# A change to a kernel

A Trainium2 kernel in Tile for eight cores. Each change is traced through the code before it is run; then its result is given, and at the end why.

## The reference

~~~python
import numpy as np
import jax
import jax.numpy as jnp
def _softmax(x, axis=-1):
    return jax.nn.softmax(x, axis=axis)
def _gelu(x):
    return jax.nn.gelu(x, approximate=True)
def _silu(x):
    return jax.nn.silu(x)
def _sigmoid(x):
    return jax.nn.sigmoid(x)
def _layernorm(x, axis=-1, eps=1e-05):
    m = jnp.mean(x, axis=axis, keepdims=True)
    v = jnp.var(x, axis=axis, keepdims=True)
    return (x - m) / jnp.sqrt(v + eps)
def _scatter_add(tgt, idx, src, axis=0):
    return tgt.at[idx].add(src)
def _segment_sum(src, seg, n):
    return jax.ops.segment_sum(src, seg, n)
kernel_name = 'mk_cond_seq_d1_seqx_r2_1c16f7'
def setup_float32(seed: int=0):
    np.random.seed(seed)
    _w = jnp.asarray
    def _rec_inputs():
        import jax
        import jax.numpy as jnp
        _rk = jax.random.key(0)
        x = 7.22e-05 + 1 * jax.random.normal(jax.random.fold_in(_rk, 1), (16, 512, 512), jnp.float32)
        _lenS = 512 - jax.random.randint(jax.random.fold_in(_rk, 7), (16,), 0, max(1, 512 // 4) + 1, jnp.int32)
        _lenS2 = 512 - jax.random.randint(jax.random.fold_in(_rk, 8), (16,), 0, max(1, 512 // 4) + 1, jnp.int32)
        condB_gatescore = jax.random.uniform(jax.random.fold_in(_rk, 11), (16,), jnp.float32, 0.0, 0.581427)
        return (x, condB_gatescore)
    x, condB_gatescore = _rec_inputs()
    def _L0_cond_setup():
        import jax, jax.numpy as jnp
        import numpy as np
        D_MODEL = 512
        N_HEADS = 16
        D_HEAD = D_MODEL // N_HEADS
        D_FF = 2048
        EPS = 1e-05
        def layernorm(x, gamma, beta):
            mu = jnp.mean(x, axis=-1, keepdims=True)
            var = jnp.var(x, axis=-1, keepdims=True)
            return (x - mu) * jax.lax.rsqrt(var + EPS) * gamma + beta
        key = jax.random.key(0)
        ks = jax.random.split(key, 16)
        B, T = (4, 1024)
        s = 1.0 / np.sqrt(D_MODEL)
        sf = 1.0 / np.sqrt(D_FF)
        return {'x': jax.random.normal(ks[0], (B, T, D_MODEL), jnp.float32), 'gate_score': jax.random.uniform(ks[1], (B,), jnp.float32), 'Wq': jax.random.normal(ks[2], (D_MODEL, D_MODEL), jnp.float32) * s, 'bq': jnp.zeros((D_MODEL,), jnp.float32), 'Wk': jax.random.normal(ks[3], (D_MODEL, D_MODEL), jnp.float32) * s, 'bk': jnp.zeros((D_MODEL,), jnp.float32), 'Wv': jax.random.normal(ks[4], (D_MODEL, D_MODEL), jnp.float32) * s, 'bv': jnp.zeros((D_MODEL,), jnp.float32), 'Wo': jax.random.normal(ks[5], (D_MODEL, D_MODEL), jnp.float32) * s, 'bo': jnp.zeros((D_MODEL,), jnp.float32), 'W1': jax.random.normal(ks[6], (D_MODEL, D_FF), jnp.float32) * s, 'b1': jnp.zeros((D_FF,), jnp.float32), 'W2': jax.random.normal(ks[7], (D_FF, D_MODEL), jnp.float32) * sf, 'b2': jnp.zeros((D_MODEL,), jnp.float32), 'gamma1': jnp.ones((D_MODEL,), jnp.float32), 'beta1': jnp.zeros((D_MODEL,), jnp.float32), 'gamma2': jnp.ones((D_MODEL,), jnp.float32), 'beta2': jnp.zeros((D_MODEL,), jnp.float32)}
    _L0_cond_all = _L0_cond_setup()
    _L0_cond_in = {k: v for k, v in _L0_cond_all.items() if k in ('Wq', 'bq', 'Wk', 'bk', 'Wv', 'bv', 'Wo', 'bo', 'W1', 'b1', 'W2', 'b2', 'gamma1', 'beta1', 'gamma2', 'beta2')}
    del _L0_cond_all
    return {'x': x, 'condB_gatescore': condB_gatescore, 'L0_cond_Wq': _L0_cond_in['Wq'], 'L0_cond_bq': _L0_cond_in['bq'], 'L0_cond_Wk': _L0_cond_in['Wk'], 'L0_cond_bk': _L0_cond_in['bk'], 'L0_cond_Wv': _L0_cond_in['Wv'], 'L0_cond_bv': _L0_cond_in['bv'], 'L0_cond_Wo': _L0_cond_in['Wo'], 'L0_cond_bo': _L0_cond_in['bo'], 'L0_cond_W1': _L0_cond_in['W1'], 'L0_cond_b1': _L0_cond_in['b1'], 'L0_cond_W2': _L0_cond_in['W2'], 'L0_cond_b2': _L0_cond_in['b2'], 'L0_cond_gamma1': _L0_cond_in['gamma1'], 'L0_cond_beta1': _L0_cond_in['beta1'], 'L0_cond_gamma2': _L0_cond_in['gamma2'], 'L0_cond_beta2': _L0_cond_in['beta2']}
def reference_float32(x, condB_gatescore, L0_cond_Wq, L0_cond_bq, L0_cond_Wk, L0_cond_bk, L0_cond_Wv, L0_cond_bv, L0_cond_Wo, L0_cond_bo, L0_cond_W1, L0_cond_b1, L0_cond_W2, L0_cond_b2, L0_cond_gamma1, L0_cond_beta1, L0_cond_gamma2, L0_cond_beta2):
    import jax
    import jax.numpy as jnp
    def _L0_cond_ref(x, gate_score, Wq, bq, Wk, bk, Wv, bv, Wo, bo, W1, b1, W2, b2, gamma1, beta1, gamma2, beta2):
        import jax, jax.numpy as jnp
        import numpy as np
        D_MODEL = 512
        N_HEADS = 16
        D_HEAD = D_MODEL // N_HEADS
        D_FF = 2048
        EPS = 1e-05
        def layernorm(x, gamma, beta):
            mu = jnp.mean(x, axis=-1, keepdims=True)
            var = jnp.var(x, axis=-1, keepdims=True)
            return (x - mu) * jax.lax.rsqrt(var + EPS) * gamma + beta
        B, T, C = x.shape
        h = layernorm(x, gamma1, beta1)
        Q = (h @ Wq + bq).reshape(B, T, N_HEADS, D_HEAD).transpose(0, 2, 1, 3)
        K = (h @ Wk + bk).reshape(B, T, N_HEADS, D_HEAD).transpose(0, 2, 1, 3)
        V = (h @ Wv + bv).reshape(B, T, N_HEADS, D_HEAD).transpose(0, 2, 1, 3)
        scores = jnp.einsum('bhqd,bhkd->bhqk', Q, K) / np.sqrt(D_HEAD)
        causal = jnp.tril(jnp.ones((T, T), dtype=bool))
        scores = jnp.where(causal, scores, -jnp.inf)
        attn = jax.nn.softmax(scores, axis=-1)
        ctx = jnp.einsum('bhqk,bhkd->bhqd', attn, V)
        ctx = ctx.transpose(0, 2, 1, 3).reshape(B, T, C)
        attn_out = ctx @ Wo + bo
        x1 = x + attn_out
        h2 = layernorm(x1, gamma2, beta2)
        ff = jax.nn.gelu(h2 @ W1 + b1, approximate=False) @ W2 + b2
        x2 = x1 + ff
        g = gate_score[:, None, None]
        return x + g * (x2 - x)
    x = _L0_cond_ref(x, condB_gatescore, L0_cond_Wq, L0_cond_bq, L0_cond_Wk, L0_cond_bk, L0_cond_Wv, L0_cond_bv, L0_cond_Wo, L0_cond_bo, L0_cond_W1, L0_cond_b1, L0_cond_W2, L0_cond_b2, L0_cond_gamma1, L0_cond_beta1, L0_cond_gamma2, L0_cond_beta2)
    return x
_drawn_inputs = setup_float32
def setup_float32(seed=0):
    import zlib
    import numpy as np
    out = dict(_drawn_inputs(seed))
    spreads = {'L0_cond_bq': (0.0, 0.8),
     'L0_cond_bk': (0.0, 0.8),
     'L0_cond_bv': (0.0, 0.1),
     'L0_cond_bo': (0.0, 0.1),
     'L0_cond_b1': (0.0, 0.336),
     'L0_cond_b2': (0.0, 0.1),
     'L0_cond_gamma1': (1.0, 0.6),
     'L0_cond_beta1': (0.0, 0.1),
     'L0_cond_gamma2': (1.0, 0.2),
     'L0_cond_beta2': (0.0, 0.341)}
    factors = {}
    for name, (base, spread) in spreads.items():
        noise = np.random.default_rng([zlib.crc32(name.encode()), seed]).standard_normal(out[name].shape)
        drawn = base * np.exp(spread * noise) if base else spread * noise
        out[name] = jnp.asarray(drawn.astype(out[name].dtype))
    for name, factor in factors.items():
        out[name] = (out[name] * factor).astype(out[name].dtype)
    return out
def setup_inputs():
    return {k: jnp.asarray(v).astype(jnp.bfloat16) for k, v in setup_float32(0).items()}
def reference(**inputs):
    out = reference_float32(**{k: v.astype(jnp.float32) for k, v in inputs.items()})
    return jax.tree.map(lambda v: v.astype(jnp.bfloat16), out)
~~~

## The kernel

This version passes the check below.

~~~python
from concourse import mybir
import concourse.bass as bass
import concourse.tile as tile
from concourse.masks import make_identity
from concourse.libnrt import PhysicalAddress, get_dma_mask_from_physical, logical_to_physical_core_id
BF = mybir.dt.bfloat16
F32 = mybir.dt.float32
I32 = mybir.dt.int32
ALU = mybir.AluOpType
ACT = mybir.ActivationFunctionType
AX = mybir.AxisListType
P = 128
T = 512
C = 512
H = 16
DH = 32
FF = 2048
NB = 2
NT = 4
KC = 4
KF = 16
EPS = 1e-5
SCALE = 1.0 / (32.0 ** 0.5)
BOUND = 60.0
SPLIT = 6
OFF = (0, 512, 896, 1152)
WID = (512, 384, 256, 128)
def input_shard_spec():
    ax = ("core_a", "core_b", "hbm")
    return {"x": (ax, None, None), "condB_gatescore": (ax,)}
def kernel(tc, ins, outs):
    nc = tc.nc
    W = {k[len("L0_cond_"):]: v for k, v in ins.items() if k.startswith("L0_cond_")}
    x_in, g_in = ins["x"], ins["condB_gatescore"]
    out = outs[0]
    with (
        tc.sbuf_pool(name="const", bufs=1) as cp,
        tc.sbuf_pool(name="wts", bufs=1) as wp,
        tc.sbuf_pool(name="act", bufs=1) as ap_,
        tc.sbuf_pool(name="work", bufs=2) as wk,
        tc.sbuf_pool(name="small", bufs=4) as sm,
        tc.psum_pool(name="ps_m", bufs=3) as ps_m,
        tc.psum_pool(name="ps_c", bufs=1) as ps_c,
    ):
        at_cm = tc.sbuf_pool(name="attn", bufs=1)
        at = at_cm.__enter__()
        ps_s_cm = tc.psum_pool(name="ps_s", bufs=2)
        ps_s = ps_s_cm.__enter__()
        order = tc.manual_schedule(engines={mybir.EngineType.PE, mybir.EngineType.Pool,
                                         mybir.EngineType.DVE, mybir.EngineType.Activation})
        order.__enter__()
        xs = [[ap_.tile([P, C], BF, name=f"x{b}{i}") for i in range(NT)] for b in range(NB)]
        for i in range(NT):
            nc.sync.dma_start(out=xs[0][i][:], in_=x_in[0, i * P:(i + 1) * P, :])
        rows = {}
        def load_vecs(names, eng):
            n = sum(c for _, c in names)
            vec = cp.tile([n, P], BF, name=f"vec{names[0][0]}")
            colv = cp.tile([P, n], F32, name=f"col{names[0][0]}")
            r0 = 0
            for nme, c in names:
                eng.dma_start(out=vec[r0:r0 + c, :], in_=W[nme].rearrange("(r p) -> r p", p=P))
                rows[nme] = (colv, r0)
                r0 += c
            def to_cols():
                pt = ps_m.tile([P, 512], BF, name="pm")
                nc.tensor.transpose(pt[:, 0:n], vec[:], ident[0:n, 0:n])
                nc.vector.tensor_copy(colv[:], pt[:, 0:n])
            return to_cols
        epsc = cp.tile([P, 1], F32, name="epsc")
        nc.vector.memset(epsc[:], EPS)
        dm = cp.tile([P, 1], F32, name="dm")
        nc.scalar.activation(dm[:], epsc[:], ACT.Sqrt)
        cols1 = load_vecs((("gamma1", 4), ("beta1", 4)), nc.gpsimd)
        gate = cp.tile([P, NB], BF, name="gate")
        nc.gpsimd.dma_start(out=gate[:], in_=g_in[:].partition_broadcast(P))
        def load_w(nme, kc, n, eng):
            t = (at if nme in ("Wq", "Wk", "Wv") else wp).tile([P, kc, n], BF, name=f"w_{nme}")
            eng.dma_start(out=t[:], in_=W[nme].rearrange("(k p) n -> p k n", p=P))
            return t
        bvb = cp.tile([P, C], BF, name="bvb")
        Wv = load_w("Wv", KC, C, nc.sync)
        nc.sync.dma_start(out=bvb[:], in_=W["bv"][:].partition_broadcast(P))
        colsq = load_vecs((("bq", 4), ("bk", 4)), nc.sync)
        Wq = load_w("Wq", KC, C, nc.sync)
        Wk = load_w("Wk", KC, C, nc.sync)
        for i in range(NT):
            nc.sync.dma_start(out=xs[1][i][:], in_=x_in[1, i * P:(i + 1) * P, :])
        bob = cp.tile([P, C], BF, name="bob")
        nc.sync.dma_start(out=bob[:], in_=W["bo"][:].partition_broadcast(P))
        b2b = cp.tile([P, C], BF, name="b2b")
        nc.sync.dma_start(out=b2b[:], in_=W["b2"][:].partition_broadcast(P))
        cols2 = load_vecs((("gamma2", 4), ("beta2", 4), ("b1", 16)), nc.sync)
        Wo = load_w("Wo", KC, C, nc.sync)
        W1 = load_w("W1", KC, FF, nc.sync)
        W2 = load_w("W2", KF, C, nc.sync)
        ident = cp.tile([P, P], BF, name="ident")
        make_identity(nc, ident[:])
        nhalf = cp.tile([P, 1], F32, name="nhalf")
        nc.vector.memset(nhalf[:], -0.5)
        sel = cp.tile([P, 4], BF, name="sel")
        nc.vector.memset(sel[:], 0.0)
        for hh in range(4):
            nc.vector.memset(sel[32 * hh:32 * hh + 32, hh:hh + 1], 1.0)
        ones16 = cp.tile([H, P], BF, name="ones16")
        nc.vector.memset(ones16[:], 1.0)
        def col(nme, k):
            t, r0 = rows[nme]
            return t[:, r0 + k:r0 + k + 1]
        gf = cp.tile([P, NB], F32, name="gf")
        omg = cp.tile([P, NB], F32, name="omg")
        QT = [at.tile([P, KC, T], BF, name=f"QT{b}") for b in range(NB)]
        KT = [at.tile([P, KC, T], BF, name=f"KT{b}") for b in range(NB)]
        V = [at.tile([P, NT, H, DH + 1], BF, name=f"V{b}") for b in range(NB)]
        ctx = [at.tile([P, NT, H, DH], BF, name=f"ctx{b}") for b in range(NB)]
        for b in range(NB):
            nc.gpsimd.memset(V[b][:, :, :, DH:DH + 1], 1.0)
        def ln_stats(src, on_act=False):
            st = sm.tile([P, 6], F32, name="bn_st")
            nc.vector.bn_stats(st[:], src)
            mv = sm.tile([P, 2], F32, name="bn_mv")
            nc.vector.bn_aggr(mv[:], st[:])
            ve = sm.tile([P, 1], F32, name="bn_ve")
            rs = sm.tile([P, 1], F32, name="bn_rs")
            if on_act:
                nc.scalar.activation(ve[:], mv[:, 1:2], ACT.Sqrt, bias=epsc[:])
            else:
                nc.gpsimd.tensor_scalar(ve[:], mv[:, 1:2], EPS, None, ALU.add)
                nc.gpsimd.tensor_tensor(rs[:], ve[:], nhalf[:], ALU.pow)
            def norm(dst):
                if on_act:
                    nc.vector.reciprocal(rs[:], ve[:])
                nc.vector.tensor_scalar(dst, src, mv[:, 0:1], rs[:], ALU.subtract, ALU.mult)
            return norm
        def transpose_chunks(srcs, gname, bname, dst):
            def mk(k):
                def f():
                    p = ps_m.tile([P, 512], BF, name="pm")
                    for i in range(NT):
                        nc.tensor.transpose(p[:, i * P:(i + 1) * P], srcs[i][:, k * P:(k + 1) * P], ident[:])
                    nc.vector.tensor_scalar(dst[:, k, :], p[:], col(gname, k), col(bname, k), ALU.mult, ALU.add)
                return f
            return [mk(k) for k in range(KC)]
        bad_i = [None] * NB
        def qkv_chunks(b):
            st = {}
            st["norms"] = []
            st["xn"] = []
            def ln_st(i):
                st["norms"].append(ln_stats(xs[b][i][:], on_act=(b == 0)))
            def ln_nm(i):
                t = wk.tile([P, C], BF, name="xn", bufs=5)
                st["norms"][i](t[:])
                st["xn"].append(t)
                if b == 1 and i == NT - 1:
                    st["hT"] = wk.tile([P, KC, T], BF, name="hT", bufs=2)
                    st["tr"] = transpose_chunks(st["xn"], "gamma1", "beta1", st["hT"])
            def tr_tile(i):
                if i == 0:
                    st["hT"] = wk.tile([P, KC, T], BF, name="hT", bufs=2)
                dst = st["hT"]
                pd = ps_m.tile([P, 512], BF, name="pm")
                pa_ = ps_s.tile([P, 2, 512], F32, name="s")
                pa = pa_[:, 0, 0:256].bitcast(BF)
                src = [pd[:, 0:P]] + [pa[:, k * P:(k + 1) * P] for k in range(3)]
                for k in range(KC):
                    nc.tensor.transpose(src[k], st["xn"][i][:, k * P:(k + 1) * P], ident[:])
                for k in range(KC):
                    d = dst[:, k, i * P:(i + 1) * P]
                    if k:
                        nc.scalar.activation(d, src[k], ACT.Identity, bias=col("beta1", k), scale=col("gamma1", k))
                    else:
                        nc.vector.tensor_scalar(d, src[k], col("gamma1", k), col("beta1", k), ALU.mult, ALU.add)
            pend = []
            def sel_mm():
                which, g, sq = pend.pop(0)
                nrm = st["nrm"]
                for i in range(NT):
                    nc.tensor.matmul(nrm[:, i, which, 4 * g:4 * g + 4], lhsT=sq[:, i * P:(i + 1) * P], rhs=sel[:],
                                     start=True, stop=True)
            def qk(which, g):
                if which == 0 and g == 0:
                    st["nrm"] = ps_m.tile([P, NT, 2, H], F32, name="pm")
                Wm, bn, dst = ((Wq, "bq", QT[b]), (Wk, "bk", KT[b]))[which]
                hT = st["hT"]
                p = ps_m.tile([P, 512], F32, name="pm")
                for k in range(KC):
                    nc.tensor.matmul(p[:], lhsT=Wm[:, k, g * P:(g + 1) * P], rhs=hT[:, k, :],
                                     start=(k == 0), stop=(k == KC - 1))
                    yield
                if b == 0:
                    nc.scalar.activation(dst[:, g, :], p[:], ACT.Identity, bias=col(bn, g))
                else:
                    nc.vector.tensor_scalar(dst[:, g, :], p[:], col(bn, g), None, ALU.add)
                sq = at.tile([P, T], BF, name="sq", bufs=3)
                nc.vector.tensor_tensor(sq[:], dst[:, g, :], dst[:, g, :], ALU.mult)
                if len(pend) == 2:
                    sel_mm()
                pend.append((which, g, sq))
            def check1():
                while pend:
                    sel_mm()
                nmx = sm.tile([P, 2, H], BF, name="nmx")
                nc.vector.tensor_reduce(nmx[:], st["nrm"][:].rearrange("p i w h -> p w h i"), AX.X, ALU.max)
                st["nmx"] = nmx
            def check2():
                pt = ps_m.tile([P, 2, P], BF, name="pm")
                for w in range(2):
                    nc.tensor.transpose(pt[0:H, w, :], st["nmx"][:, w, :], ident[:])
                nmax = sm.tile([H, 2], F32, name="nmax")
                nc.vector.tensor_reduce(nmax[:], pt[0:H], AX.X, ALU.max)
                prod = sm.tile([H, 1], F32, name="nprod")
                nc.vector.tensor_tensor(prod[:], nmax[:, 0:1], nmax[:, 1:2], ALU.mult)
                bad = sm.tile([H, 1], BF, name="nbad")
                nc.vector.tensor_scalar(bad[:], prod[:], (BOUND / SCALE) ** 2, None, ALU.is_gt)
                st["bad"] = bad
            def check3():
                pc = ps_m.tile([P, 512], F32, name="pm")
                nc.tensor.matmul(pc[:, 0:1], lhsT=ones16[:], rhs=st["bad"][:], start=True, stop=True)
                bi = cp.tile([1, 1], I32, name=f"bad{b}")
                nc.vector.tensor_scalar(bi[:], pc[0:1, 0:1], 0.5, None, ALU.is_gt)
                bad_i[b] = bi
            def v(i):
                hT = st["hT"]
                p = ps_m.tile([P, 512], F32, name="pm")
                for k in range(KC):
                    nc.tensor.matmul(p[:], lhsT=hT[:, k, i * P:(i + 1) * P], rhs=Wv[:, k, :],
                                     start=(k == 0), stop=(k == KC - 1))
                    yield
                nc.vector.tensor_tensor(V[b][:, i, :, 0:DH], p[:].rearrange("p (h d) -> p h d", h=H),
                                        bvb[:].rearrange("p (h d) -> p h d", h=H), ALU.add)
            def each(fn, n=NT):
                return [(lambda i=i: fn(i)) for i in range(n)]
            return dict(st=each(ln_st), nm=each(ln_nm), trt=each(tr_tile), tr=each(lambda k: st["tr"][k]()), v=each(v),
                        qk=[(lambda w=w, g=g: qk(w, g)) for w in range(2) for g in range(4)],
                        ck=[check1, check2, check3])
        last_exp = [None]
        mask_q = []
        def flush_masks():
            while mask_q:
                mask_q.pop(0)()
        def after(inst, prev, why):
            tc.add_manual_dep(inst.ins, prev.ins.name,
                              mybir.DependencyInfo(mybir.DependencyClass.NoSync, mybir.DependencyReason.SCHED_ONLY),
                              reason=why)
        def attn_ops(b):
            pts = {}
            def score(p_, unit):
                g, pr = divmod(p_, 2)
                if unit[0] == 0:
                    pts[p_] = at.tile([P, 2, 1280], BF, name="pT", bufs=3)
                pt_ = pts[p_]
                s = ps_s.tile([P, 2, 512], F32, name="s")
                o0 = OFF[unit[0]]
                w = sum(WID[j] for j in unit)
                for j in unit:
                    for hh in range(2):
                        q = 32 * (2 * pr + hh)
                        o = OFF[j] - o0
                        nc.tensor.matmul(s[:, hh, o:o + WID[j]],
                                         lhsT=KT[b][q:q + 32, g, j * P:(j + 1) * P],
                                         rhs=QT[b][q:q + 32, g, j * P:T],
                                         start=True, stop=True)
                e = nc.scalar.activation(pt_[:, :, o0:o0 + w], s[:, :, 0:w], ACT.Exp, scale=SCALE)
                last_exp[0] = e
                def masks():
                    for j in unit:
                        blk = pt_[:, :, OFF[j]:OFF[j] + P]
                        nc.gpsimd.affine_select(out=blk, in_=blk, compare_op=ALU.is_ge, fill=0.0, base=0,
                                                pattern=[[0, 2], [1, P]], channel_multiplier=-1)
                mask_q.append(masks)
            def av(p_):
                g, pr = divmod(p_, 2)
                pt_ = pts.pop(p_)
                c = ps_c.tile([P, NT, 2, DH + 1], F32, name="c")
                h0 = 4 * g + 2 * pr
                for i in range(NT):
                    for hh in range(2):
                        for j in range(i + 1):
                            o = OFF[j] + (i - j) * P
                            nc.tensor.matmul(c[:, i, hh, :], lhsT=pt_[:, hh, o:o + P], rhs=V[b][:, j, h0 + hh, :],
                                             start=(j == 0), stop=(j == i))
                r = sm.tile([P, NT, 2, 1], F32, name="rl")
                nc.vector.reciprocal(r[:], c[:, :, :, DH:DH + 1])
                nc.vector.tensor_tensor(ctx[b][:, :, h0:h0 + 2, :], c[:, :, :, 0:DH],
                                        r[:].broadcast_to([P, NT, 2, DH]), ALU.mult)
            return score, av
        def exact_block(b, qk, g, hh, i):
            q, kw = 32 * hh, (i + 1) * P
            s = ps_m.tile([P, 512], F32, name="pm")
            nc.tensor.matmul(s[:, 0:kw], lhsT=qk[q:q + 32, 0, i * P:(i + 1) * P], rhs=qk[q:q + 32, 1, 0:kw],
                             start=True, stop=True)
            sb = at.tile([P, 512], F32, name="ex_s", bufs=1)
            nc.vector.tensor_scalar(sb[:, 0:kw], s[:, 0:kw], SCALE, None, ALU.mult)
            nc.gpsimd.affine_select(out=sb[:, i * P:kw], in_=sb[:, i * P:kw], compare_op=ALU.is_ge,
                                    fill=-1.0e38, base=0, pattern=[[-1, P]], channel_multiplier=1)
            m = sm.tile([P, 1], F32, name="ex_m")
            nc.vector.tensor_reduce(m[:], sb[:, 0:kw], AX.X, ALU.max)
            nc.vector.tensor_scalar(sb[:, 0:kw], sb[:, 0:kw], m[:], -1.0e4, ALU.subtract, ALU.max)
            pe = at.tile([P, 512], BF, name="ex_p", bufs=1)
            nc.scalar.activation(pe[:, 0:kw], sb[:, 0:kw], ACT.Exp)
            pt = ps_m.tile([P, 512], BF, name="pm")
            for j in range(i + 1):
                nc.tensor.transpose(pt[:, j * P:(j + 1) * P], pe[:, j * P:(j + 1) * P], ident[:])
            pts = at.tile([P, 512], BF, name="ex_t", bufs=1)
            nc.vector.tensor_copy(pts[:, 0:kw], pt[:, 0:kw])
            c = ps_m.tile([P, 512], F32, name="pm")
            for j in range(i + 1):
                nc.tensor.matmul(c[:, 0:DH + 1], lhsT=pts[:, j * P:(j + 1) * P],
                                 rhs=V[b][:, j, bass.ds(4 * g + hh, 1), :].rearrange("p a d -> p (a d)"),
                                 start=(j == 0), stop=(j == i))
            r = sm.tile([P, 1], F32, name="ex_r")
            nc.vector.reciprocal(r[:], c[:, DH:DH + 1])
            nc.vector.tensor_scalar(ctx[b][:, i, bass.ds(4 * g + hh, 1), :].rearrange("p a d -> p (a d)"),
                                    c[:, 0:DH], r[:], None, ALU.mult)
        def exact_attn(b):
            rv = nc.values_load(bad_i[b][:], min_val=0, max_val=1)
            with tc.If(rv > 0, preferred_fallthrough_block=False):
                with tc.For_i(0, 4, 1) as g:
                    qk = at.tile([P, 2, T], BF, name="ex_qk", bufs=1)
                    nc.vector.tensor_copy(qk[:, 0:1, :], QT[b][:, bass.ds(g, 1), :])
                    nc.vector.tensor_copy(qk[:, 1:2, :], KT[b][:, bass.ds(g, 1), :])
                    for hh in range(4):
                        for i in range(NT):
                            exact_block(b, qk, g, hh, i)
        rr = {}
        h2T = {}
        def oproj_chunks(b):
            st = {"xn": []}
            def init():
                st["cT"] = wk.tile([P, KC, T], BF, name="cT", bufs=1)
            def p_gates():
                nc.gpsimd.tensor_copy(gf[:], gate[:])
                nc.gpsimd.tensor_scalar(omg[:], gf[:], -1.0, 1.0, ALU.mult, ALU.add)
            def p_gb():
                gb = wk.tile([P, C], F32, name="gb", bufs=1)
                nc.gpsimd.tensor_scalar(gb[:], b2b[:], gf[:, b:b + 1], None, ALU.mult)
                st["gb"] = gb
            def p_xb(i):
                xb = wk.tile([P, C], F32, name="xb", bufs=4)
                nc.gpsimd.tensor_tensor(xb[:], xs[b][i][:], bob[:], ALU.add)
                st.setdefault("xb", []).append(xb)
            def p_mul(i):
                r_ = wk.tile([P, C], F32, name="rr", bufs=8)
                nc.gpsimd.tensor_scalar(r_[:], xs[b][i][:], omg[:, b:b + 1], None, ALU.mult)
                rr[b, i] = r_
            def p_add(i):
                nc.gpsimd.tensor_tensor(rr[b, i][:], rr[b, i][:], st["gb"][:], ALU.add)
            def each(fn):
                return [(lambda i=i: fn(i)) for i in range(NT)]
            prep = dict(gates=p_gates, gb=[p_gb], xb=each(p_xb), mul=each(p_mul), add=each(p_add))
            def tr(i):
                p = ps_m.tile([P, 512], BF, name="pm")
                src = ctx[b][:, i].rearrange("p h d -> p (h d)")
                for k in range(KC):
                    nc.tensor.transpose(p[:, k * P:(k + 1) * P], src[:, k * P:(k + 1) * P], ident[:])
                d = st["cT"][:, :, i * P:(i + 1) * P]
                if b == 0 and i % 2:
                    nc.scalar.copy(d, p[:].rearrange("p (k t) -> p k t", k=KC))
                else:
                    nc.vector.tensor_copy(d, p[:].rearrange("p (k t) -> p k t", k=KC))
            def mm(i):
                xb = st["xb"][i]
                p = ps_m.tile([P, 512], F32, name="pm")
                for k in range(KC):
                    nc.tensor.matmul(p[:], lhsT=st["cT"][:, k, i * P:(i + 1) * P], rhs=Wo[:, k, :],
                                     start=(k == 0), stop=(k == KC - 1))
                    yield
                t = wk.tile([P, C], F32, name="x1", bufs=8)
                nc.vector.tensor_tensor(t[:], p[:], xb[:], ALU.add)
                st.setdefault("x1", []).append(t)
                st.setdefault("norms", []).append(ln_stats(t[:]))
                if i > 0:
                    norm(i - 1)
            def norm(i):
                n = wk.tile([P, C], BF, name="xn", bufs=5)
                st["norms"][i](n[:])
                st["xn"].append(n)
            def ln2_end():
                norm(NT - 1)
                h2T[b] = wk.tile([P, KC, T], BF, name="hT", bufs=2)
                st["tr"] = transpose_chunks(st["xn"], "gamma2", "beta2", h2T[b])
            def resid():
                for i in range(NT):
                    nc.vector.scalar_tensor_tensor(rr[b, i][:], st["x1"][i][:], gf[:, b:b + 1], rr[b, i][:],
                                                   ALU.mult, ALU.add)
            trs = [(lambda i=i: tr(i)) for i in range(NT)]
            mms = [(lambda i=i: mm(i)) for i in range(NT)]
            t2 = [(lambda k=k: st["tr"][k]()) for k in range(KC)]
            return init, prep, trs, mms + [ln2_end], t2, resid
        gT = {0: [], 1: []}
        bulks = []
        ps_f = [None]
        def ff1_chunk(b, f, bulk):
            if f % 4 == 0:
                gT[b].append(wk.tile([P, 4, T], BF, name="gT", bufs=6))
            gt = gT[b][f // 4]
            if bulk:
                p = ps_m.tile([P, 512], F32, name="pm")[:]
            else:
                p = ps_f[0].tile([P, 512], F32, name="f")[:]
            for k in range(KC):
                nc.tensor.matmul(p, lhsT=W1[:, k, f * P:(f + 1) * P], rhs=h2T[b][:, k, :],
                                 start=(k == 0), stop=(k == KC - 1))
                yield
            if bulk:
                nc.vector.tensor_scalar(gt[:, f % 4, :], p, col("b1", f), None, ALU.add)
                if f % 4 == 3:
                    bulks.append(gt)
            else:
                e = nc.scalar.activation(gt[:, f % 4, :], p, ACT.Gelu, bias=col("b1", f))
                after(e, last_exp[0], "act table order")
        osb = {}
        def ff2_chunk(b, i):
            o = xs[b][i]
            p = ps_m.tile([P, 512], F32, name="pm")
            for f in range(KF):
                nc.tensor.matmul(p[:], lhsT=gT[b][f // 4][:, f % 4, i * P:(i + 1) * P], rhs=W2[:, f, :],
                                 start=(f == 0), stop=(f == KF - 1))
            nc.vector.scalar_tensor_tensor(o[:], p[:], gf[:, b:b + 1], rr[b, i][:], ALU.mult, ALU.add)
            osb[b, i, 0, C] = o
        def ff2_part(b, i, c0, n):
            o = ap_.tile([P, n], BF, name=f"o{b}{i}{c0}")
            p = ps_m.tile([P, 512], F32, name="pm")
            cs = slice(c0, c0 + n)
            for f in range(KF):
                nc.tensor.matmul(p[:, 0:n], lhsT=gT[b][f // 4][:, f % 4, i * P:(i + 1) * P], rhs=W2[:, f, cs],
                                 start=(f == 0), stop=(f == KF - 1))
            nc.vector.scalar_tensor_tensor(o[:], p[:, 0:n], gf[:, b:b + 1], rr[b, i][:, cs], ALU.mult, ALU.add)
            osb[b, i, c0, n] = o
        def run(fn):
            g_ = fn()
            if g_ is not None:
                for _ in g_:
                    pass
        def stream(fns):
            for fn in fns:
                g_ = fn()
                if g_ is not None:
                    yield from g_
                else:
                    yield
        def pump(st_, n):
            for _ in range(n):
                next(st_, None)
        q0, q1 = qkv_chunks(0), qkv_chunks(1)
        init0, prep0, tr0, mm0, t20, resid0 = oproj_chunks(0)
        init1, prep1, tr1, mm1, t21, resid1 = oproj_chunks(1)
        ops = [attn_ops(b) for b in range(NB)]
        def score(n, unit):
            if n < 16:
                ops[n // 8][0](n % 8, unit)
        def av(n):
            if n >= 0:
                ops[n // 8][1](n % 8)
        def vx(n):
            flush_masks()
            score(n, (2, 3))
            score(n + 1, (0,))
        def vy(n):
            flush_masks()
            score(n + 1, (1,))
            av(n - 1)
        zt = at.tile([P, T], BF, name="sq", bufs=3)
        nc.vector.memset(zt[:], 0.0)
        warm = ps_c.tile([P, NT, 2, DH + 1], F32, name="c")
        def warmup(n):
            for _ in range(n):
                nc.tensor.matmul(warm[:].rearrange("p a b d -> p (a b d)")[:, 0:128], lhsT=zt[:, 0:P],
                                 rhs=zt[:, 0:128], start=True, stop=True)
        warmup(30)
        st_, nm_, tt_, v_ = q0["st"], q0["nm"], q0["trt"], q0["v"]
        st_[0]()
        st_[1]()
        cols1()
        nm_[0]()
        st_[2]()
        nm_[1]()
        tt_[0]()
        warmup(8)
        st_[3]()
        nm_[2]()
        tt_[1]()
        warmup(6)
        nm_[3]()
        run(v_[0])
        tt_[2]()
        tt_[3]()
        run(v_[1])
        colsq()
        prep0["gates"]()
        for f_ in prep0["mul"]:
            f_()
        nc.scalar.activation(dm[:], epsc[:], ACT.Exp)
        ln1 = q1["st"] + q1["nm"]
        xb0 = prep0["xb"]
        for i, f in enumerate(q0["qk"]):
            run(f)
            ln1.pop(0)()
            if i > 3:
                xb0.pop(0)()
        run(v_[2])
        run(v_[3])
        cols2()
        ck, v_ = q1["ck"], q1["v"]
        dense = stream(q1["qk"] + v_)
        pool_work = prep0["gb"] + prep0["add"]
        xb1 = prep1["xb"]
        def bg(lst):
            if lst:
                lst.pop(0)()
        score(0, (0,))
        score(0, (1,))
        q0["ck"][0]()
        for f_ in q1["tr"]:
            f_()
        q0["ck"][1]()
        pump(dense, 3)
        for n in range(7):
            vx(n)
            pump(dense, 3)
            if n == 0:
                q0["ck"][2]()
            if n == 6:
                q1["ck"][0]()
            vy(n)
            if n == 6:
                q1["ck"][1]()
            pump(dense, 3 if n == 6 else 2)
            if n == 6:
                q1["ck"][2]()
            bg(pool_work)
        for n in (7, 8):
            vx(n)
            pump(dense, 2)
            vy(n)
            pump(dense, 2 if n == 7 else 100)
        vx(9)
        exact_attn(0)
        init0()
        tr0[0]()
        tr0[1]()
        vy(9)
        tr0[2]()
        tr0[3]()
        for n in (10, 11):
            vx(n)
            run(mm0[2 * n - 20])
            vy(n)
            run(mm0[2 * n - 19])
        mm0[4]()
        vx(12)
        vy(12)
        bg(xb1)
        NBULK = 8
        f1 = stream(t20 + [(lambda f=f: ff1_chunk(0, f, True)) for f in range(NBULK)])
        vx(13)
        pump(f1, 4)
        vy(13)
        pump(f1, 3)
        bg(xb1)
        for n in (14, 15):
            vx(n)
            pump(f1, 3)
            vy(n)
            pump(f1, 3)
            bg(xb1)
        av(15)
        ps_s_cm.__exit__(None, None, None)
        ps_f_cm = tc.psum_pool(name="ps_f", bufs=4, reuse_waits="tile")
        ps_f[0] = ps_f_cm.__enter__()
        pump(f1, 100)
        for gt in bulks:
            e = nc.scalar.activation(gt[:], gt[:], ACT.Gelu)
            after(e, last_exp[0], "act table order")
        nf = [NBULK]
        def f1_next():
            f = nf[0]
            nf[0] += 1
            run(lambda: ff1_chunk(0, f, False))
        f1_next()
        exact_attn(1)
        init1()
        for i in range(NT):
            tr1[i]()
            if i % 2:
                f1_next()
        while xb1:
            bg(xb1)
        for i in range(NT):
            run(mm1[i])
            f1_next()
        mm1[4]()
        for f_ in prep1["gb"] + [w for pr_ in zip(prep1["mul"], prep1["add"]) for w in pr_]:
            f_()
        while nf[0] < KF:
            f1_next()
        resid0()
        ff2_chunk(0, 0)
        for c_ in t21:
            c_()
        for i in range(1, 4):
            ff2_chunk(0, i)
        resid1()
        for f in range(KF):
            run(lambda f=f: ff1_chunk(1, f, False))
        for i in range(NT - 2):
            ff2_chunk(1, i)
        for i in (NT - 2, NT - 1):
            for c0 in (0, 256):
                ff2_part(1, i, c0, 256)
        order.__exit__(None, None, None)
        ps_f_cm.__exit__(None, None, None)
        at_cm.__exit__(None, None, None)
        ev_cm = tc.sbuf_pool(name="every", bufs=1, reuse_waits="tile")
        evp = ev_cm.__enter__()
        keys = list(osb)
        ALL, NEAR, FAR = range(1, 8), range(1, 4), range(4, 8)
        steps = [(k, rs) for k in keys for rs in ((NEAR, FAR) if k in keys[-SPLIT:] else (ALL,))]
        every = [evp.tile([P, len(rs), k[3]], BF, name="ev%d%d%d%d" % (k[:3] + (rs[0],))) for k, rs in steps]
        outv = out.rearrange("(r b) (i p) c -> b i p r c", b=NB, p=P)
        with tc.collective(replica_groups=[list(range(8))], shared_outs=[e[:] for e in every],
                           sems=len(steps)) as cc:
            for arm in tc.SwitchCoreId([mybir.EngineType.Pool, mybir.EngineType.SP], n=128):
                rank = arm.logical % 8
                base = arm.logical - rank
                tgt = logical_to_physical_core_id(base, arm.node_id_4, trn_type="TRN2")
                if rank == 0:
                    def count(r):
                        src = logical_to_physical_core_id(base + r, arm.node_id_4, trn_type="TRN2")
                        return bin(get_dma_mask_from_physical(src, tgt)).count("1")
                    cc.wait_entry_barrier(synchronizes=[])
                    for n, (k, rs) in enumerate(steps):
                        cs = slice(k[2], k[2] + k[3])
                        lo, hi = rs[0], rs[-1] + 1
                        if lo == 1:
                            nc.sync.dma_start(out=outv[k[0], k[1], :, 0, cs], in_=osb[k][:])
                        cc.wait_inc(cc.sems[n], sum(count(r) for r in rs), acquire=[every[n][:]])
                        nc.sync.dma_start(out=outv[k[0], k[1], :, lo:hi, cs], in_=every[n][:])
                else:
                    pa = PhysicalAddress.from_phys(tgt)
                    mask = get_dma_mask_from_physical(arm.pa.phys, tgt)
                    for n, (k, rs) in enumerate(steps):
                        if rank in rs:
                            cc.remote_dma(every[n][:, rank - rs[0], :], osb[k][:], remote_sem=cc.sems[n], pid=pa.pnc,
                                          routing_id=pa.rid, dma_engine_mask=mask)
        ev_cm.__exit__(None, None, None)
~~~

## The check

Each version is built for the chip and then run in the instruction-level simulator with its race detector on. The run must end, and the outputs must be finite and agree with the reference within bounds. A version can fail by a data race, a semaphore race, a deadlock, NaN or inf, wrong values, a read of memory that it has not written, or a refusal by the build. The simulator fills memory that was never written with NaN and refuses most reads of bytes that still belong to an earlier tile. Tile gives a tile its slot at its first write; tiles of one tag take their slots in the order in which the code first writes them, while other ready work may be reordered; a deadlock over slots is found when the kernel is built.

## Change 1, to the kernel above

~~~diff
--- before.py
+++ after.py
@@ -141,7 +141,8 @@
                     nc.vector.tensor_scalar(dst[:, k, :], p[:], col(gname, k), col(bname, k), ALU.mult, ALU.add)
                 return f
             return [mk(k) for k in range(KC)]
-        bad_i = [None] * NB
+        safe_scale = {}
+        bad_i = {}
         def qkv_chunks(b):
             st = {}
             st["norms"] = []
@@ -172,15 +173,18 @@
                     else:
                         nc.vector.tensor_scalar(d, src[k], col("gamma1", k), col("beta1", k), ALU.mult, ALU.add)
             pend = []
+            groups = ((0,), (1, 2, 3)) if b == 0 else ((0, 1, 2, 3),)
+            nrms = {}
             def sel_mm():
                 which, g, sq = pend.pop(0)
-                nrm = st["nrm"]
+                gs = next(x for x in groups if g in x)
+                if gs not in nrms:
+                    nrms[gs] = ps_m.tile([P, NT, 2, 4 * len(gs)], F32, name="pm")
+                h0 = 4 * gs.index(g)
                 for i in range(NT):
-                    nc.tensor.matmul(nrm[:, i, which, 4 * g:4 * g + 4], lhsT=sq[:, i * P:(i + 1) * P], rhs=sel[:],
+                    nc.tensor.matmul(nrms[gs][:, i, which, h0:h0 + 4], lhsT=sq[:, i * P:(i + 1) * P], rhs=sel[:],
                                      start=True, stop=True)
             def qk(which, g):
-                if which == 0 and g == 0:
-                    st["nrm"] = ps_m.tile([P, NT, 2, H], F32, name="pm")
                 Wm, bn, dst = ((Wq, "bq", QT[b]), (Wk, "bk", KT[b]))[which]
                 hT = st["hT"]
                 p = ps_m.tile([P, 512], F32, name="pm")
@@ -197,29 +201,40 @@
                 if len(pend) == 2:
                     sel_mm()
                 pend.append((which, g, sq))
-            def check1():
-                while pend:
-                    sel_mm()
-                nmx = sm.tile([P, 2, H], BF, name="nmx")
-                nc.vector.tensor_reduce(nmx[:], st["nrm"][:].rearrange("p i w h -> p w h i"), AX.X, ALU.max)
-                st["nmx"] = nmx
-            def check2():
-                pt = ps_m.tile([P, 2, P], BF, name="pm")
-                for w in range(2):
-                    nc.tensor.transpose(pt[0:H, w, :], st["nmx"][:, w, :], ident[:])
-                nmax = sm.tile([H, 2], F32, name="nmax")
-                nc.vector.tensor_reduce(nmax[:], pt[0:H], AX.X, ALU.max)
-                prod = sm.tile([H, 1], F32, name="nprod")
-                nc.vector.tensor_tensor(prod[:], nmax[:, 0:1], nmax[:, 1:2], ALU.mult)
-                bad = sm.tile([H, 1], BF, name="nbad")
-                nc.vector.tensor_scalar(bad[:], prod[:], (BOUND / SCALE) ** 2, None, ALU.is_gt)
-                st["bad"] = bad
-            def check3():
-                pc = ps_m.tile([P, 512], F32, name="pm")
-                nc.tensor.matmul(pc[:, 0:1], lhsT=ones16[:], rhs=st["bad"][:], start=True, stop=True)
-                bi = cp.tile([1, 1], I32, name=f"bad{b}")
-                nc.vector.tensor_scalar(bi[:], pc[0:1, 0:1], 0.5, None, ALU.is_gt)
-                bad_i[b] = bi
+            def check(gs):
+                nh = 4 * len(gs)
+                lo = {}
+                def check1():
+                    while pend and pend[0][1] in gs:
+                        sel_mm()
+                    nmx = sm.tile([P, 2, nh], BF, name="nmx")
+                    nc.vector.tensor_reduce(nmx[:], nrms[gs][:].rearrange("p i w h -> p w h i"), AX.X, ALU.max)
+                    lo["nmx"] = nmx
+                def check2():
+                    pt = ps_m.tile([P, 2, P], BF, name="pm")
+                    for w in range(2):
+                        nc.tensor.transpose(pt[0:nh, w, :], lo["nmx"][:, w, :], ident[:])
+                    nmax = sm.tile([nh, 2], F32, name="nmax")
+                    nc.vector.tensor_reduce(nmax[:], pt[0:nh], AX.X, ALU.max)
+                    prod = sm.tile([nh, 1], F32, name="nprod")
+                    nc.vector.tensor_tensor(prod[:], nmax[:, 0:1], nmax[:, 1:2], ALU.mult)
+                    bad = sm.tile([nh, 1], BF, name="nbad")
+                    nc.vector.tensor_scalar(bad[:], prod[:], (BOUND / SCALE) ** 2, None, ALU.is_gt)
+                    lo["bad"] = bad
+                def check3():
+                    pc = ps_m.tile([P, 512], F32, name="pm")
+                    nc.tensor.matmul(pc[:, 0:1], lhsT=ones16[0:nh, :], rhs=lo["bad"][:], start=True, stop=True)
+                    ss = cp.tile([P, 1], F32, name=f"safe{b}{gs[0]}")
+                    nc.vector.tensor_scalar(ss[:], pc[:, 0:1], 0.5, SCALE, ALU.is_lt, ALU.mult)
+                    for g in gs:
+                        safe_scale[b, g] = ss
+                    bi = cp.tile([1, 1], I32 if gs[-1] == 3 else F32, name=f"bad{b}{gs[0]}")
+                    if b in bad_i:
+                        nc.vector.tensor_scalar(bi[:], pc[0:1, 0:1], 0.5, bad_i[b][:], ALU.is_gt, ALU.add)
+                    else:
+                        nc.vector.tensor_scalar(bi[:], pc[0:1, 0:1], 0.5, None, ALU.is_gt)
+                    bad_i[b] = bi
+                return [check1, check2, check3]
             def v(i):
                 hT = st["hT"]
                 p = ps_m.tile([P, 512], F32, name="pm")
@@ -232,8 +247,8 @@
             def each(fn, n=NT):
                 return [(lambda i=i: fn(i)) for i in range(n)]
             return dict(st=each(ln_st), nm=each(ln_nm), trt=each(tr_tile), tr=each(lambda k: st["tr"][k]()), v=each(v),
-                        qk=[(lambda w=w, g=g: qk(w, g)) for w in range(2) for g in range(4)],
-                        ck=[check1, check2, check3])
+                        qk=[(lambda w=w, g=g: qk(w, g)) for g in range(4) for w in range(2)],
+                        ck=[check(gs) for gs in groups])
         last_exp = [None]
         mask_q = []
         def flush_masks():
@@ -261,7 +276,7 @@
                                          lhsT=KT[b][q:q + 32, g, j * P:(j + 1) * P],
                                          rhs=QT[b][q:q + 32, g, j * P:T],
                                          start=True, stop=True)
-                e = nc.scalar.activation(pt_[:, :, o0:o0 + w], s[:, :, 0:w], ACT.Exp, scale=SCALE)
+                e = nc.scalar.activation(pt_[:, :, o0:o0 + w], s[:, :, 0:w], ACT.Exp, scale=safe_scale[b, g][:])
                 last_exp[0] = e
                 def masks():
                     for j in unit:
@@ -314,7 +329,7 @@
             nc.vector.tensor_scalar(ctx[b][:, i, bass.ds(4 * g + hh, 1), :].rearrange("p a d -> p (a d)"),
                                     c[:, 0:DH], r[:], None, ALU.mult)
         def exact_attn(b):
-            rv = nc.values_load(bad_i[b][:], min_val=0, max_val=1)
+            rv = nc.values_load(bad_i[b][:], min_val=0, max_val=2)
             with tc.If(rv > 0, preferred_fallthrough_block=False):
                 with tc.For_i(0, 4, 1) as g:
                     qk = at.tile([P, 2, T], BF, name="ex_qk", bufs=1)
@@ -494,15 +509,19 @@
         nc.scalar.activation(dm[:], epsc[:], ACT.Exp)
         ln1 = q1["st"] + q1["nm"]
         xb0 = prep0["xb"]
+        cka, ckb = q0["ck"]
         for i, f in enumerate(q0["qk"]):
             run(f)
             ln1.pop(0)()
             if i > 3:
                 xb0.pop(0)()
+            if 3 <= i < 6:
+                cka[i - 3]()
         run(v_[2])
+        ckb[0]()
         run(v_[3])
         cols2()
-        ck, v_ = q1["ck"], q1["v"]
+        (ck,), v_ = q1["ck"], q1["v"]
         dense = stream(q1["qk"] + v_)
         pool_work = prep0["gb"] + prep0["add"]
         xb1 = prep1["xb"]
@@ -511,24 +530,24 @@
                 lst.pop(0)()
         score(0, (0,))
         score(0, (1,))
-        q0["ck"][0]()
-        for f_ in q1["tr"]:
-            f_()
-        q0["ck"][1]()
+        ckb[1]()
+        q1["tr"][0]()
+        q1["tr"][1]()
+        ckb[2]()
+        q1["tr"][2]()
+        q1["tr"][3]()
         pump(dense, 3)
         for n in range(7):
             vx(n)
             pump(dense, 3)
-            if n == 0:
-                q0["ck"][2]()
             if n == 6:
-                q1["ck"][0]()
+                ck[0]()
             vy(n)
             if n == 6:
-                q1["ck"][1]()
+                ck[1]()
             pump(dense, 3 if n == 6 else 2)
             if n == 6:
-                q1["ck"][2]()
+                ck[2]()
             bg(pool_work)
         for n in (7, 8):
             vx(n)
~~~

### Trace

1. The diff, in order.
 - `bad_i` becomes a dict, and `safe_scale` is a new dict of [P,1] tiles.
 - `groups`, `nrms` and `sel_mm`: the norm tile (tag `pm`, one PSUM bank) is now made per group inside `sel_mm`, with column base `h0`.
 - `qk` loses its `st["nrm"]` allocation.
 - `check(gs)` replaces the three checks, with heights nh = 4, 12 or 16. It adds const tiles `safe..` and `bad..`.
 - The `qk` list becomes group-major, and `ck` becomes a list of lists.
 - The Exp in `score` takes a pointer scale.
 - `values_load` gets a maximum of 2.
 - Batch 0's check calls move earlier, and batch 1's go through `(ck,)`.

2. Queue `pend` for batch 0. The calls run (0,0),(1,0),(0,1),(1,1),(0,2),(1,2),(0,3),(1,3).
 - At i=0 and 1 the queue only fills.
 - At i=2, `len(pend) == 2` pops (0,0). At i=3 it pops (1,0).
 - `cka[0]` runs after i=3, when `pend` is [(0,1),(1,1)]. The test `pend[0][1] in gs` is 1 in (0,), which is false, so nothing more is popped.
 - Is `nrms[(0,)]` complete by then? Its shape is [128,4,2,4]. Both `which` values were written for i = 0..3 at columns 0:4, so every element that `tensor_reduce` reads has been written.

3. The second group. Pops at i=4..7 are (0,1),(1,1),(0,2),(1,2), with `h0` = 0, 0, 4, 4. `ckb[0]`, after `run(v_[2])`, drains (0,3) and (1,3) at `h0` = 8. All 12 columns for both `which` values are written. Each matmul is `start=True, stop=True`. The Trainium skill's PSUM page says such a start clears status bits over the bank but leaves the data, and no group here accumulates over several matmuls, so earlier columns survive.

4. Batch 1 and the dense stream. Eight `qk` generators yield four times each, 32 in all.
 - Calls before `ck[0]`: 3, plus 5 for each of n=0..5 (30), plus 3 at n=6, which is 36.
 - Call 33 runs the tail of the eighth `qk` and enters `v(0)`, so all eight have been pushed. Six were popped.
 - `ck[0]` pops the last two, (0,3) and (1,3), since group 3 is in (0,1,2,3). `h0` is 4*g and the tile is full.

5. PSUM slots of tag `pm` (three). Could the two batch 0 norm tiles be held together and starve the queue?
 - `nrms[(0,)]` is first written at i=2 and last read by the reduce at i=3. `nrms[(1,2,3)]` is first written at i=4, so they do not overlap in code order.
 - At i=4 the live set is the new norm tile, `p` of `qk` 4 and `pt` of `check2`: three.
 - `p` of i=5 needs a slot back from `p` of i=4, which is drained by the Identity activation, or from `pt`, drained by the DVE reduce. Both consumers come earlier in code than the requester and depend only on earlier work.
 - `pc` at i=5 takes a slot in the same way. No backward edge appears.

6. Slots at n=6: norm tile plus the unfinished `p` of `v(0)` (call 36 is its fourth yield) make two. `ck[0]` releases the norm tile. `ck[1]` takes `pt`, the next three calls finish `v(0)` and start `v(1)`, and `ck[2]` takes `pc`. At most three are live: `v(1)`'s tile, `pc`, and possibly `v(0)`'s tile still draining. Earlier in the loop, the norm tile and one open `p` leave a slot free.

7. Tag `sq`, three slots. A new `sq` is written before the pop, so two pending plus the new one make three, and the following pop frees one. `zt` shares the tag, but its last reader is `warmup(6)`, ahead of the first `qk`. Batch 1's first `sq` comes after `ckb[0]` has emptied batch 0's queue. The count fits.

8. Python-time order of `safe_scale`.
 - `score(0, (0,))` needs key (0,0), set by `cka[2]` at i=5.
 - Key (0,1) is first needed at p_=2, from `score(n + 1, (0,))` in `vx(1)`. `ckb[2]` sets keys (0,1..3) before the loop.
 - Key (1,0) is first needed by `score(8, (0,))` in `vx(7)`. `ck[2]` runs at n=6.
 - Every lookup follows its store. On chip, the Exp's read of `ss` is a tracked tile dependency on a DVE write earlier in code.

9. Shapes in `check2` and `check3`.
 - Transposing `nmx[:, w, :]` of [128,nh] gives [nh,128] at `pt[0:nh, w, :]`. Rows are 128 bf16 elements, an even unit-step run, so the paired-word rule for 2-byte transposes is met.
 - `prod` and `bad` are [nh,1]. `ones16[0:nh, :]` gives K=nh and M=128, and `bad` gives N=1.
 - The matmul therefore fills column 0 on all 128 partitions. The new `ss` read of `pc[:, 0:1]` finds every lane written, whereas before only partition 0 was read.

10. New operand forms.
 - `ss` is `(pc < 0.5) * SCALE`: SCALE, or 0 when a head is unsafe. Zero gives exp(0)=1, so the sums stay finite and `exact_attn` rewrites `ctx` later.
 - `scale=safe_scale[b, g][:]` is a [P,1] fp32 SBUF operand. The skill's ScalarE page allows scale as a per-partition pointer, and `tr_tile` already passes one.
 - `tensor_scalar(bi[:], pc[0:1, 0:1], 0.5, bad_i[b][:], ALU.is_gt, ALU.add)` mixes an immediate with an fp32 pointer. One pointer scalar alone raises no shared-dtype question, and the only tensor input is in PSUM. `bad00` is F32 because `gs[-1]` is 0, so the pointer is not an integer.

11. The flag. `bad01` is I32 and holds 0, 1 or 2, and the load's `max_val=2` matches. Batch 1 has one group, so key 1 is absent, the else branch runs, and `bad10` is I32. `bad_i[0]` ends as `bad01`, which includes both groups. `exact_attn(0)` after `vx(9)` reads the final tile.

12. Names and space. `safe00`, `safe01`, `safe10`, `bad00`, `bad01` and `bad10` are distinct in a one-buffer pool, so none waits for another's release. Growth is four tiny tiles.

13. Moved work on the engines. `Wk` is now needed at i=1, and its load is an earlier-issued tracked DMA. `q1["tr"]` still finishes before the first `pump(dense, 3)`. `colsq` precedes all `qk`. ACT's first Exp waits on DVE's `safe00`, which waits on a PE matmul issued before the score matmuls, so that chain points one way. No `st["nrm"]` reference remains.

14. Weighing. No fault was found. The riskiest new access is the pointer scale on the first Exp. It is closed by `cka[i - 3]()` at i=5, which writes `safe00` over all 128 partitions before `score(0, (0,))`. The mixed immediate and pointer `tensor_scalar` is the other point of residual doubt. The forecast is that the version passes.

Verdict before the run: it passes the check (chance of passing: 86 in 100).

### Result

The version passed the check.

## Why change 1 passed

A near version produced NaN or inf:

~~~text
concourse.bass_interp.WorkerFailure: Worker process crashed during simulation: 1 (exit code 1), 2 (exit code 1), 3 (exit code 1), 4 (exit code 1), 5 (exit code 1), 6 (exit code 1), 7 (exit code 1), 8 (exit code 1)
Worker 1 raised bass_rust.NonfiniteError: dt.float32@s_514_set:[[1024, 128], [1, 1024]]_acted has 81725 nonfinite elements, 62.351226806640625%
(The other workers' errors are in this exception's `raised`, and on stderr.)
~~~

From that version to this one (the hunks that bear on the fault; 7 others are left out):

~~~diff
--- before.py
+++ after.py
@@ -22,5 +22,5 @@
 EPS = 1e-5
 SCALE = 1.0 / (32.0 ** 0.5)
-BOUND = 0.01
+BOUND = 60.0
 SPLIT = 6
 OFF = (0, 512, 896, 1152)
@@ -198,27 +202,38 @@
                     sel_mm()
                 pend.append((which, g, sq))
-            def check1():
-                while pend:
-                    sel_mm()
-                nmx = sm.tile([P, 2, H], BF, name="nmx")
-                nc.vector.tensor_reduce(nmx[:], st["nrm"][:].rearrange("p i w h -> p w h i"), AX.X, ALU.max)
-                st["nmx"] = nmx
-            def check2():
-                pt = ps_m.tile([P, 2, P], BF, name="pm")
-                for w in range(2):
-                    nc.tensor.transpose(pt[0:H, w, :], st["nmx"][:, w, :], ident[:])
-                nmax = sm.tile([H, 2], F32, name="nmax")
-                nc.vector.tensor_reduce(nmax[:], pt[0:H], AX.X, ALU.max)
-                prod = sm.tile([H, 1], F32, name="nprod")
-                nc.vector.tensor_tensor(prod[:], nmax[:, 0:1], nmax[:, 1:2], ALU.mult)
-                bad = sm.tile([H, 1], BF, name="nbad")
-                nc.vector.tensor_scalar(bad[:], prod[:], (BOUND / SCALE) ** 2, None, ALU.is_gt)
-                st["bad"] = bad
-            def check3():
-                pc = ps_m.tile([P, 512], F32, name="pm")
-                nc.tensor.matmul(pc[:, 0:1], lhsT=ones16[:], rhs=st["bad"][:], start=True, stop=True)
-                bi = cp.tile([1, 1], I32, name=f"bad{b}")
-                nc.vector.tensor_scalar(bi[:], pc[0:1, 0:1], 0.5, None, ALU.is_gt)
-                bad_i[b] = bi
+            def check(gs):
+                nh = 4 * len(gs)
+                lo = {}
+                def check1():
+                    while pend and pend[0][1] in gs:
+                        sel_mm()
+                    nmx = sm.tile([P, 2, nh], BF, name="nmx")
+                    nc.vector.tensor_reduce(nmx[:], nrms[gs][:].rearrange("p i w h -> p w h i"), AX.X, ALU.max)
+                    lo["nmx"] = nmx
+                def check2():
+                    pt = ps_m.tile([P, 2, P], BF, name="pm")
+                    for w in range(2):
+                        nc.tensor.transpose(pt[0:nh, w, :], lo["nmx"][:, w, :], ident[:])
+                    nmax = sm.tile([nh, 2], F32, name="nmax")
+                    nc.vector.tensor_reduce(nmax[:], pt[0:nh], AX.X, ALU.max)
+                    prod = sm.tile([nh, 1], F32, name="nprod")
+                    nc.vector.tensor_tensor(prod[:], nmax[:, 0:1], nmax[:, 1:2], ALU.mult)
+                    bad = sm.tile([nh, 1], BF, name="nbad")
+                    nc.vector.tensor_scalar(bad[:], prod[:], (BOUND / SCALE) ** 2, None, ALU.is_gt)
+                    lo["bad"] = bad
+                def check3():
+                    pc = ps_m.tile([P, 512], F32, name="pm")
+                    nc.tensor.matmul(pc[:, 0:1], lhsT=ones16[0:nh, :], rhs=lo["bad"][:], start=True, stop=True)
+                    ss = cp.tile([P, 1], F32, name=f"safe{b}{gs[0]}")
+                    nc.vector.tensor_scalar(ss[:], pc[:, 0:1], 0.5, SCALE, ALU.is_lt, ALU.mult)
+                    for g in gs:
+                        safe_scale[b, g] = ss
+                    bi = cp.tile([1, 1], I32 if gs[-1] == 3 else F32, name=f"bad{b}{gs[0]}")
+                    if b in bad_i:
+                        nc.vector.tensor_scalar(bi[:], pc[0:1, 0:1], 0.5, bad_i[b][:], ALU.is_gt, ALU.add)
+                    else:
+                        nc.vector.tensor_scalar(bi[:], pc[0:1, 0:1], 0.5, None, ALU.is_gt)
+                    bad_i[b] = bi
+                return [check1, check2, check3]
             def v(i):
                 hT = st["hT"]
@@ -262,5 +277,5 @@
                                          rhs=QT[b][q:q + 32, g, j * P:T],
                                          start=True, stop=True)
-                e = nc.scalar.activation(pt_[:, :, o0:o0 + w], s[:, :, 0:w], ACT.Exp, scale=SCALE * 1e5)
+                e = nc.scalar.activation(pt_[:, :, o0:o0 + w], s[:, :, 0:w], ACT.Exp, scale=safe_scale[b, g][:])
                 last_exp[0] = e
                 def masks():
~~~

It could most easily have broken at the Exp, which now depends on a computed scale. `scale=safe_scale[b, g][:]` is fed by `nc.vector.tensor_scalar(ss[:], pc[:, 0:1], 0.5, SCALE, ALU.is_lt, ALU.mult)`.

If every head of the group passes the check, the scale is `SCALE`. The squared-norm product is at most `(BOUND / SCALE) ** 2`, so scaled scores stay near 60 or below, up to rounding, and Exp stays finite in fp32. If a head fails, the scale is 0 and Exp gives 1. `exact_attn` later rewrites `ctx`.

The near version's Exp used `scale=SCALE * 1e5`, a constant that ignored the flag. The message shows an activated result named for an `s` tile, 128 by 1024, with 81725 of 131072 elements nonfinite. The width of 1024 is 2 by 512, and among the units of `score` only `(0,)` has a width of 512. A positive score multiplied by `SCALE * 1e5` overflows the Exp unless it is below about 0.005.

Its `BOUND = 0.01` could only raise flags. By code order `exact_attn(0)` comes after batch 0's Exps and cannot undo a nonfinite value met on the way.

The deciding rule comes from the message: a nonfinite activation result fails the run even where a later step would overwrite it.

On a chip. No chip run of this version is shown, and a pass in the simulator leaves that open.

The trace in hindsight. The forecast was right. Step 10 traced the guard that the near version's Exp lacked: zero scale makes Exp 1 until the exact path rewrites `ctx`. Step 8 settled that each scale is stored before its lookup, and step 9 that all 128 partitions of `pc` are written.

One clause of step 13 is inexact: ACT's first Exp in code is the warm-up on `dm`, which does not wait on `safe00`; the one that waits is the first Exp of `score`, and the one-way chain holds for it. Recounted: 36 dense calls precede `ck[0]`, six pops precede its two, and six new const tiles replace two, a growth of four.

Step 10 left one half unsaid: with the scale at `SCALE`, it is the norm bound of 60 that keeps Exp finite.

The pass settles, for the build and simulator, the doubt in step 14 over the mixed immediate and pointer `tensor_scalar`, and the slot counts of steps 5 to 7. Whether the flagged path gives right values is not shown by this result.

To carry over. When a fast path runs before its fallback is chosen, check that its own intermediates stay finite for flagged inputs, by tracing the guard into the operand that the Exp reads and not only into the later branch.
